# A change to a kernel

A Trainium2 kernel in raw Bass for eight cores. Each change is traced through the code before it is run; then its result is given, and at the end why.

## The inputs

The reference program's inputs, by name, type and shape, before any split over the cores:

~~~text
L0_attn_hidden_states: float32 [8, 512, 128]
L0_attn_Wq: float32 [128, 128]
L0_attn_Wk: float32 [128, 128]
L0_attn_Wv: float32 [128, 128]
L0_attn_Wb: float32 [128, 4]
L0_attn_conv_w_q: float32 [128, 4]
L0_attn_conv_w_k: float32 [128, 4]
L0_attn_conv_w_v: float32 [128, 4]
L0_attn_fir_short_w: float32 [4, 32, 5]
L0_attn_fir_long_w: float32 [4, 32, 64]
L0_attn_mlp_w1: float32 [144, 128]
L0_attn_mlp_b1: float32 [128]
L0_attn_mlp_w2: float32 [128, 4]
L0_attn_mlp_b2: float32 [4]
L0_attn_logit_temp: float32 [1]
L0_attn_conv_res_logit: float32 [4]
L0_attn_rms_w: float32 [32]
L0_attn_Wo: float32 [128, 128]
L0_ffn_W_r: float32 [128, 128]
L0_ffn_W_k: float32 [128, 128]
L0_ffn_W_v: float32 [128, 128]
L0_ffn_mu_r: float32 [128]
L0_ffn_mu_k: float32 [128]
L1_attn_in_proj_w: float32 [512, 128]
L1_attn_conv1d_w: float32 [256, 1, 4]
L1_attn_conv1d_bias: float32 [256]
L1_attn_x_proj_w: float32 [96, 256]
L1_attn_dt_proj_w: float32 [256, 64]
L1_attn_dt_proj_b: float32 [256]
L1_attn_A_log: float32 [256, 16]
L1_attn_D: float32 [256]
L1_attn_conv1db_w: float32 [256, 1, 4]
L1_attn_conv1db_bias: float32 [256]
L1_attn_x_projb_w: float32 [96, 256]
L1_attn_dt_projb_w: float32 [256, 64]
L1_attn_dt_projb_b: float32 [256]
L1_attn_A_b_log: float32 [256, 16]
L1_attn_D_b: float32 [256]
L1_attn_out_proj_w: float32 [128, 256]
L1_attn_fft_conv_w: float32 [512, 512, 5]
L1_attn_fft_conv_b: float32 [512]
L1_ffn_integration_weight: float32 [128]
L1_ffn_mu: float32 [128]
L1_ffn_router_w1: float32 [128, 32]
L1_ffn_router_b1: float32 [32]
L1_ffn_router_w2: float32 [32, 8]
L1_ffn_router_b2: float32 [8]
L1_ffn_halt_w1: float32 [128, 32]
L1_ffn_halt_b1: float32 [32]
L1_ffn_halt_w2: float32 [32, 1]
L1_ffn_halt_b2: float32 [1]
L1_ffn_expert_w1: float32 [8, 256, 64]
L1_ffn_expert_b1: float32 [8, 64]
L1_ffn_expert_w2: float32 [8, 64, 384]
L1_ffn_expert_b2: float32 [8, 384]
L1_ffn_shared_w1: float32 [256, 64]
L1_ffn_shared_b1: float32 [64]
L1_ffn_shared_w2: float32 [64, 384]
L1_ffn_shared_b2: float32 [384]
L1_ffn_shared_weight: float32 []
L1_ffn_refine_w1: float32 [128, 256]
L1_ffn_refine_b1: float32 [256]
L1_ffn_refine_w2: float32 [256, 128]
L1_ffn_refine_b2: float32 [128]
~~~

## The kernel

This version passes the check below. Parts that the changes do not touch are left out, as marked.

~~~python
import concourse.bass as bass
from concourse import mybir
from contextlib import ExitStack
import numpy as np
F32 = mybir.dt.float32
BF16 = mybir.dt.bfloat16
ALU = mybir.AluOpType
ACT = mybir.ActivationFunctionType
AXX = mybir.AxisListType.X
B, L, D = 8, 512, 128
H, DK, CH = 4, 32, 32
NCH = L // CH
FIR_S, FIR_L = 5, 64
NS = 16
NT = L // 128
TAPS = 5
NF = L // 2 + 3
NC = NF + 4
NE, HE = 8, 64
# ... lines 20 to 25 stand in the diff
LN_EXP = "natural_log_exp_and_others"
SOFTPLUS = "softplus"
def shape_tables():
    p = np.arange(128)
    blk = (p[:, None] // 32 == p[None, :] // 32).astype(np.float32)
    i, j = p[:, None] % 32, np.arange(32)[None, :]
    t = {"ident": np.eye(128), "ones_mean": np.full((128, 128), 1 / 128), "head_ones": blk, "head_mean": blk / 32,
         "ident_st": (i == j)}
    for s in (1, 2, 4, 8):
        off = ((i // (2 * s) == j // (2 * s)) & (i // s % 2 == 1) & (j // s % 2 == 0)).astype(np.float32)
        t[f"level{s}"] = off + (i == j) if s > 1 else -off.reshape(4, 32, 32).transpose(0, 2, 1).reshape(128, 32)
    t["row_low"], t["row_high"] = (p % 32 < 16), (p % 32 >= 16)
    t["causal_st"], t["strict_st"] = (i <= j), (i < j)
    sel = np.zeros((128, 4, 16))
    for s in range(4):
        for h in range(4):
            sel[32 * h:32 * h + 32, s, 4 * s + h] = 1 / 32
    t["stat_sel"] = sel.reshape(128, 64)
    prob = np.zeros((128, 4, 128))
    for h in range(4):
        for k in range(4):
            prob[4 * h + k, k, 32 * h:32 * h + 32] = 1
    t["prob_sel"] = prob.reshape(128, 512)
    t["floor"] = np.tile(np.array([0.08, 0.08, 0, 0]), (128, 4))
    t["dec"] = np.tile(np.arange(8, 0, -1.0), (128, 1))
    wsel = np.zeros((128, 2, 128))
    wsel[16, 0], wsel[17, 1] = 1, 1
    t["wsel"] = wsel.reshape(128, 256)
    return {k: np.asarray(v, np.float32).reshape(128, -1) for k, v in t.items()}
def dft_tables():
    k = np.arange(L)
    a = 2 * np.pi * ((k[:, None] * k[None]) % L) / L
    time = np.stack([np.cos(a), np.sin(a)])[:, :, :NF].reshape(2, NT, 128, NF).transpose(2, 0, 1, 3)
# ... lines 59 to 90 left out
REPS = ((73, 74), (76, 77), (78, 79), (81, 82), (10, 11), (12, 13), (14, 15), (16, 17))
# ... lines 92 to 94 left out
class Sems(dict):
    def __init__(self, nc, stack, stage):
        self.nc, self.stack, self.stage = nc, stack, stage
    def __missing__(self, name):
        self[name] = self.stack.enter_context(self.nc.semaphore(f"{self.stage}_{name}"))
# ... lines 100 to 117 left out
class Mem:
    def __init__(self, nc, ctx):
# ... lines 120 to 123 left out
        self.eye = sb("identities", [128, 160], BF16)
# ... lines 125 to 130 left out
        self.ones = sb("ones_mean", [128, 128])[:, :]
# ... lines 132 to 140 left out
        self.loads = Sems(nc, ctx, "loaded")
# ... lines 142 to 146 left out
        self.ps = [ctx.enter_context(nc.psum_tensor(f"ps{i}", [128, 512], F32)) for i in range(8)]
# ... lines 148 to 153 left out
    def s(self, i):
        return self.work[:, i, :]
# ... lines 156 to 158 left out
class Half:
    def __init__(self, m, h):
        self.m, self.h_no, self.L, self.NT = m, h, L // 2, NT // 2
        self.cols = slice(self.L * h, self.L * h + self.L)
        self.ones, self.small, self.sel, self.W, self.T = m.ones, m.small, m.sel, m.W, m.T
        self.xd, self.hd = m.xd[:, self.cols], m.hd[:, self.cols]
        self.ps = [m.ps[4 * h + i % 4][:, 0:self.L] for i in range(8)]
    def s(self, i):
        return self.m.work[:, i, self.cols]
SM = {"temp": 0, "res": 1, "pconst": 5, "sw": 21, "omsw": 22, "A": 23, "one_mu_r": 87, "one_mu_k": 88}
COMPUTE = ("tensor", "vector", "scalar", "gpsimd")
def emit(eng, parts):
    due = [(next(p, None), i, p) for i, p in enumerate(parts)]
    due = [x for x in due if x[0] is not None]
    while due:
        _, i, p = due.pop(due.index(min(due, key=lambda x: x[:2])))
# ... lines 175 to 177 left out
class Stream:
    def __init__(self, *stages, pace=1.0):
        self.stages, self.pace = stages, pace
        self.engines = [e for e in COMPUTE if any(e in progs for _, (_, progs) in stages)]
    def program(self, engine, eng, sems, met):
        for i, (start, (_, progs)) in enumerate(self.stages):
            if i and engine in self.engines:
                yield start
                eng.drain().then_inc(met, 1)
                eng.wait_ge(met, i * len(self.engines))
                if isinstance(sems[i], StageSems):
                    eng.drain()
                if isinstance(sems[i - 1], StageSems) and engine == "gpsimd":
                    eng.sem_clear(sems[i - 1].numbers())
            elif i and engine in progs:
                yield start
                eng.wait_ge(met, i * len(self.engines))
                if isinstance(sems[i], StageSems):
                    eng.drain()
            if engine in progs:
                for t in progs[engine](eng, sems[i]):
                    yield start + self.pace * t
def stage_sems(nc, stack, stream, count):
    if "gpsimd" not in stream.engines or len(stream.stages) == 1:
        return [Sems(nc, stack, name) for _, (name, _) in stream.stages]
    pools = [[stack.enter_context(nc.semaphore(f"pool{side}_{i}")) for i in range(count)] for side in range(2)]
    return [StageSems(pools[i % 2]) for i in range(len(stream.stages))]
def run_block(nc, *streams):
    streams = [x if isinstance(x, Stream) else Stream((0, x)) for x in streams]
    with ExitStack() as st:
        sems = [stage_sems(nc, st, x, STAGE_SEMS) for x in streams]
        mets = [st.enter_context(nc.semaphore(f"stage_met_{i}")) for i in range(len(streams))]
        with nc.Block() as block:
            for engine, open_ in (("sync", block.sync), ("tensor", block.tensor), ("vector", block.vector),
                                  ("scalar", block.scalar), ("gpsimd", block.gpsimd)):
                if any(engine in progs for x in streams for _, (_, progs) in x.stages):
                    open_(lambda eng, engine=engine: emit(eng, [x.program(engine, eng, sems[i], mets[i]) for i, x in enumerate(streams)]))
# ... lines 215 to 229 stand in the diff
    v.wait_ge(S["ln_mean"], 1)
    nc.vector.tensor_tensor(m.s(scr[0]), x, m.ps[banks[0]][:, :], ALU.subtract).then_inc(S["ln_centred"], 1)
    yield 7
    v.wait_ge(S["ln_centred"], 1)
    v.wait_ge(S["ln_rstd"], 1)
    nc.vector.tensor_tensor(h, m.s(scr[0]), m.s(scr[2]), ALU.mult).then_inc(S["h_ready"], 1)
def ln_scalar(nc, a, S, m, scr, banks):
    nc.scalar.preload_act_table_set(LN_EXP)
    yield 2
    a.wait_ge(S["ln_centred"], 1)
    nc.scalar.activation(m.s(scr[1]), m.s(scr[0]), ACT.Square).then_inc(S["ln_squared"], 1)
    yield 4
    a.wait_ge(S["ln_var"], 1)
    nc.scalar.activation(m.s(scr[2]), m.ps[banks[1]][:, :], ACT.Ln, bias=m.small[:, 120:121]).then_inc(S["ln_log"], 1)
    yield 5
    a.wait_ge(S["ln_log"], 1)
    nc.scalar.activation(m.s(scr[2]), m.s(scr[2]), ACT.Exp, scale=-0.5).then_inc(S["ln_rstd"], 1)
TAPS_AT, PREP_AT, BASIS_AT = DWORK + 25, DWORK + 28, DWORK + 30
def prep_of(m):
    return m.work[:, PREP_AT:PREP_AT + 2, :].rearrange("p a n -> p (a n)")
def load_all(sp, m, d):
    two = lambda slot: m.work[:, slot:slot + 2, :].rearrange("p a n -> p (a n)")
    n = m.loads
    sp.dma_start(m.x[:, :], d["x"].rearrange("o c t -> (o c) t")).then_inc(n["x"], 16)
    sp.dma_start(prep_of(m)[:, 0:640], d["prep"]).then_inc(n["prep"], 16)
    sp.dma_start(m.work[:, TAPS_AT:TAPS_AT + 3, :], d["taps"].rearrange("p (a n) -> p a n", a=3)).then_inc(n["taps"], 16)
    sp.dma_start(m.t[:, :], d["tab"]).then_inc(n["tables"], 16)
    at = WAT["fir_l"][0]
    for j in range(SHIFTS):
        src = d["w"][:, at + SHIFTS - 1 - j:at + FIR_L - j].rearrange("(q c) k -> c q k", q=4)
        sp.dma_start(raw_taps(m)[32 * j:32 * j + 32, :, 0:FIR_L - SHIFTS + 1], src).then_inc(n["tap_weights"], 16)
    sp.dma_start(m.w[:, 0:W_FIRST], d["w"][:, 0:W_FIRST]).then_inc(n["w_first"], 16)
# ... lines 262 to 275 left out
def constants(nc, m):
# ... lines 277 to 341 left out
    def gpsimd(g, S):
        yield 0
        g.wait_ge(m.loads["tables"], 16)
        nc.gpsimd.tensor_copy(m.eye[:, 0:128], m.T("ident"))
        nc.gpsimd.tensor_copy(m.eye[:, 128:160], m.T("ident_st")).then_inc(m.marks["identities"], 1)
        nc.gpsimd.tensor_copy(m.sel[:, 0:8, :].rearrange("p q (r c) -> p (q r) c", c=32), m.T("ident_st").unsqueeze(2).to_broadcast([128, 32, 32]))
        experts = m.sel[:, 8:15, :].rearrange("p n (e c) -> p (n e) c", e=2)
        for to, first in ((0, 0), (7, 9)):
            nc.gpsimd.tensor_copy(experts[:, to:to + 7, :], m.T("ident")[:, first:first + 7].unsqueeze(2).to_broadcast([128, 7, 64]))
# ... lines 351 to 359 left out
STREAM_ABS, STREAM_SQ = (65, 80, 29, 30), (66, 81, 82, 32)
ST = 31
MEAN_PS, SQ_PS, ABS_PS, HID_PS = 5, 7, 6, (1, 2, 4, 0)
# ... lines 363 to 410 left out
def stream_stat(nc, m, what, s, first=0, end=L, start=False, stop=False):
    bank, row, src = {"mean": (MEAN_PS, 0, streams_of(m)[s]), "sq": (SQ_PS, 32, m.s(STREAM_SQ[s])), "abs": (ABS_PS, 64, m.s(STREAM_ABS[s]))}[what]
    return nc.tensor.matmul(m.ps[bank][row:row + 16, first:end], m.T("stat_sel")[:, 16 * s:16 * s + 16], src[:, first:end], start=start, stop=stop)
def hidden(nc, m, h, first=0, end=L):
    return nc.tensor.matmul(m.ps[HID_PS[h]][:, first:end], m.W("W1x"), m.h[:, first:end], start=(first == 0), stop=False)
def st_over_chunks(mask):
    return mask.unsqueeze(1).to_broadcast([128, NCH, 32])
def l0_inputs(nc, m, d):
# ... lines 419 to 431 left out
    def tap_weights(g, S):
# ... lines 433 to 435 left out
        for q in range(4):
            nc.gpsimd.tensor_tensor(stacked_taps(m)[:, q, 0:FIR_GROUPS, :], m.T("ident_st").unsqueeze(1).to_broadcast([128, FIR_GROUPS, 32]),
                                    weights[:, q, :].unsqueeze(2).to_broadcast([128, FIR_GROUPS, 32]), ALU.mult).then_inc(m.marks["tap_weights"], 1)
    def tensor(pe, S):
        yield 0
        yield from ln_tensor(nc, pe, S, m, m.x[:, :], (0, 1, 2), (0, 1), loaded=16)
# ... lines 442 to 457 left out
    def scalar(a, S):
        yield 0
        yield from ln_scalar(nc, a, S, m, (0, 1, 2), (0, 1))
# ... lines 461 to 478 left out
    def vector(v, S):
        yield 0
        link = linker(v, S["chain"])
        nc.vector.memset(m.ones, 1 / 128)
# ... lines 483 to 487 left out
        nc.vector.memset(m.small[:, 122:123], 1.0).then_inc(S["zeros"], 1)
        for t in ln_vector(nc, v, S, m, m.x[:, :], m.h, (0, 1, 2), (0, 1)):
            yield t
            if t == 7:
                v.wait_ge(m.loads["prep"], 16)
                v.wait_ge(m.loads["taps"], 16)
                for p in (2, 0, 1):
                    nc.vector.tensor_tensor(m.qkvw[:, p, :, :], prep_of(m)[:, 128 * p:128 * p + 128].unsqueeze(1).to_broadcast([128, 4, 128]),
# ... lines 496 to 527 left out
def l0_delta(nc, m):
    cols = lambda n: slice(32 * n, 32 * n + 32)
    GRP = NCH // 2
# ... lines 531 to 542 left out
    gmask = lambda name: m.T(name).unsqueeze(1).to_broadcast([128, GRP, 32])
    state = lambda n: m.s(ST_ALL)[:, cols(n)]
    halves = lambda bank: m.ps[bank][:, :].rearrange("p (a t) -> p a t", a=2)
# ... lines 546 to 550 left out
    eye, eye_st = m.eye[:, 0:128], m.eye[:, 128:160].unsqueeze(1).to_broadcast([128, GRP, 32])
    def tensor(pe, S):
# ... lines 553 to 559 left out
        def stacked(bank, slot, rhs, g):
            for n in chunks(g):
                last = by_head(m.ps[bank][:, cols(n)], slot, n, rhs[:, cols(n)])
            return last
        def paired(bank, slot, rhs, g):
            for n in chunks(g):
                last = by_head(halves(bank)[:, :, cols(n % GRP)], slot, n, rhs[:, :, cols(n)])
            return last
        def identity(g):
            nc.tensor.matmul(m.ps[Z_PS[g]][:, gcol(g)], eye, eye_st, start=True, stop=False)
        def by_blocks(bank, blocks, rhs, g):
            for n in chunks(g):
                last = nc.tensor.matmul(halves(bank)[:, :, cols(n % GRP)], blocks[:, n, :, :], rhs[:, :, cols(n)], start=True, stop=True)
            return last
        def added(bank, slot, rhs, g):
            for n in chunks(g):
                for h in range(H):
                    q = slice(DK * h, DK * h + DK)
                    last = nc.tensor.matmul(m.ps[bank][q, cols(n)], m.s(slot)[q, cols(n)], rhs[q, cols(n)], start=False, stop=(n == chunks(g)[-1]))
# ... lines 579 to 813 left out
def l0_gate(nc, m):
# ... lines 815 to 822 left out
    b16 = lambda ap: ap.unsqueeze(2).to_broadcast([128, 16, 4])
    def tensor(pe, S):
        yield 0
        stream_stat(nc, m, "mean", D_STREAM, stop=True).then_inc(S["mean"], 1)
        pe.wait_ge(S["squared"], 1)
        stream_stat(nc, m, "sq", D_STREAM, stop=True).then_inc(S["sq_sum"], 1)
        pe.wait_ge(S["abs"], 1)
        stream_stat(nc, m, "abs", D_STREAM, stop=True).then_inc(S["abs_sum"], 1)
        for h in range(4):
            yield 16 + 2.2 * h
            if h == 0:
                pe.wait_ge(S["root"], 1)
                pe.wait_ge(S["magnitude"], 1)
                pe.wait_ge(S["stats"], 2)
            nc.tensor.matmul(m.ps[HID_PS[h]][:, :], m.W("W1s")[:, 128 * h:128 * h + 128], m.s(ST), start=False, stop=True).then_inc(S["hid"], 1)
        for h in range(4):
            yield 26 + 0.7 * h
            pe.wait_ge(S["gelu"], h + 1)
            for t in range(NT):
                c = 16 * t + 4 * h
                last = nc.tensor.matmul(m.ps[LOGIT_PS][:, c:c + 4], m.s(HG + h)[:, 128 * t:128 * t + 128], m.W("W2"), start=True, stop=True)
        last.then_inc(S["logits"], 1)
        yield 32
        pe.wait_ge(S["probs"], 1)
        for t in range(NT):
            last = nc.tensor.transpose(m.ps[PROB_PS][0:16, 128 * t:128 * t + 128], pr[:, 16 * t:16 * t + 16], m.T("ident"))
        last.then_inc(S["probs_t"], 1)
        yield 34
        pe.wait_ge(S["probs_sb"], 1)
        for k in range(4):
            nc.tensor.matmul(m.ps[PB[k]][:, :], m.T("prob_sel")[0:16, 128 * k:128 * k + 128], m.s(PRT)[0:16, :], start=True, stop=True).then_inc(S["prob_bc"], 1)
        yield 42
        pe.wait_ge(S["o_sq"], 1)
        nc.tensor.matmul(m.ps[NORM_PS][:, :], m.T("head_mean"), m.s(T1), start=True, stop=True).then_inc(S["o_ms"], 1)
# ... lines 857 to 862 stand in the diff
        nc.scalar.activation(m.s(STREAM_ABS[D_STREAM]), streams[D_STREAM], ACT.Abs).then_inc(S["abs"], 1)
        a.wait_ge(S["mean"], 1)
        nc.scalar.activation(m.s(M2)[32:48, :], m.ps[MEAN_PS][0:16, :], ACT.Square).then_inc(S["mean_sq"], 1)
        a.wait_ge(S["sq_sum"], 1)
        nc.scalar.activation(m.s(ST)[96:112, :], m.ps[SQ_PS][32:48, :], ACT.Sqrt, scale=32.0).then_inc(S["root"], 1)
        a.wait_ge(S["abs_sum"], 1)
        nc.scalar.activation(m.s(ST)[64:80, :], m.ps[ABS_PS][64:80, :], ACT.Copy).then_inc(S["magnitude"], 1)
        nc.scalar.preload_act_table_set(GELU_TANH)
        for h in range(4):
            yield 18 + 2.2 * h
            a.wait_ge(S["hid"], h + 1)
            nc.scalar.activation(m.s(HG + h), m.ps[HID_PS[h]][:, :], ACT.Gelu, bias=m.W("b1")).then_inc(S["gelu"], 1)
        nc.scalar.preload_act_table_set(LN_EXP)
        yield 30
        a.wait_ge(S["shifted"], 1)
        nc.scalar.activation(pr, lg, ACT.Exp).then_inc(S["exp"], 1)
        yield 33
        a.wait_ge(S["probs_t"], 1)
        nc.scalar.activation(m.s(PRT)[0:16, :], m.ps[PROB_PS][0:16, :], ACT.Copy).then_inc(S["probs_sb"], 1)
        yield 41
        a.wait_ge(S["o"], 1)
        nc.scalar.activation(m.s(T1), m.s(O), ACT.Square).then_inc(S["o_sq"], 1)
        yield 43
        a.wait_ge(S["o_ms"], 1)
        nc.scalar.activation(m.s(T2), m.ps[NORM_PS][:, :], ACT.Ln, bias=m.small[:, 120:121]).then_inc(S["o_ln"], 1)
        a.wait_ge(S["o_ln"], 1)
        nc.scalar.activation(m.s(T2), m.s(T2), ACT.Exp, scale=-0.5).then_inc(S["o_rstd"], 1)
    def vector(v, S):
        yield 0
        link = linker(v, S["chain"])
        yield 13
        v.wait_ge(S["mean_sq"], 1)
# ... lines 895 to 899 left out
        v.wait_ge(S["logits"], 1)
        link(nc.vector.scalar_tensor_tensor(j4(lg), j4(m.ps[LOGIT_PS][:, 0:64]), m.small[:, 0:1], m.small[:, 98:102].unsqueeze(1).to_broadcast([128, 16, 4]), ALU.mult, ALU.add))
        link(nc.vector.tensor_reduce(mx, j4(lg), AXX, ALU.max))
        nc.vector.tensor_tensor(j4(lg), j4(lg), b16(mx), ALU.subtract).then_inc(S["shifted"], 1)
        yield 31
        v.wait_ge(S["exp"], 1)
        link(nc.vector.tensor_reduce(rs, j4(pr), AXX, ALU.add))
        link(nc.vector.reciprocal(rs, rs))
        link(nc.vector.scalar_tensor_tensor(j4(pr), j4(pr), 1.0 - 2.0 * 0.08, b16(rs), ALU.mult, ALU.mult))
        pc = m.small[:, 5:21].unsqueeze(1).to_broadcast([128, 4, 16])
        t16 = lambda ap: ap.rearrange("p (t k) -> p t k", t=4)
        nc.vector.tensor_tensor(t16(pr), t16(pr), pc, ALU.add).then_inc(S["probs"], 1)
        yield 35
        v.wait_ge(S["prob_bc"], 1)
        link(nc.vector.tensor_tensor(m.s(O), streams[0], m.ps[PB[0]][:, :], ALU.mult))
        for k in range(1, 4):
            yield 35 + 1.5 * k
            v.wait_ge(S["prob_bc"], k + 1)
            link(nc.vector.tensor_tensor(m.s(T2), streams[k], m.ps[PB[k]][:, :], ALU.mult))
            add = nc.vector.tensor_tensor(m.s(O), m.s(O), m.s(T2), ALU.add)
            if k < 3:
                link(add)
        add.then_inc(S["o"], 1)
        yield 47
        v.wait_ge(S["o"], 1)
        v.wait_ge(S["o_rstd"], 1)
        nc.vector.scalar_tensor_tensor(m.s(T2), m.s(O), m.W("rms"), m.s(T2), ALU.mult, ALU.mult).then_inc(S["o_norm"], 1)
        yield 49
        v.wait_ge(S["proj"], 1)
        nc.vector.tensor_tensor(m.x[:, :], m.x[:, :], m.ps[PROJ_PS][:, :], ALU.add)
    return "gate", {"tensor": tensor, "vector": vector, "scalar": scalar}
def l0_ffn(nc, m):
# ... lines 932 to 953 stand in the diff
        yield 15
        v.wait_ge(S["relu"], 1)
        nc.vector.tensor_tensor(m.s(K2), m.s(K), m.s(K), ALU.mult).then_inc(S["k_act"], 1)
        yield 17
        v.wait_ge(S["kv"], 1)
        v.wait_ge(S["r"], 1)
        nc.vector.scalar_tensor_tensor(m.s(R), m.s(R), 1.0, m.ps[4][:, :], ALU.add, ALU.mult).then_inc(S["rv"], 1)
        v.wait_ge(S["rv"], 1)
        nc.vector.scalar_tensor_tensor(m.x[:, :], m.s(R), 0.5, m.x[:, :], ALU.mult, ALU.add)
    return "ffn", {"tensor": tensor, "vector": vector, "scalar": scalar}
C_PC = 3
C_ZS, C_ROWS = 8, 10
C_X1 = (4, 5, 6, 7)
SKIP = 29
C_XT, C_XP, C_T = 18, 20, 23
C_ACC = 33
C_CREP, C_H, C_DBU, C_HC = 0, (4, 5, 31, 80), (22, 75, 6, 7), 23
C_XC = (18, 19, 20, 21)
C_YQ, C_U = 35, 35
YW = NC + 4
def channel_spectra(m):
    return m.work[:, C_YQ:C_YQ + 3, :].rearrange("p a n -> p (a n)")[:, 0:4 * YW].rearrange("p (k n) -> p k n", k=4)
C_TH = (2, 32)
ROW_ORDER = [2 * e + k for k in range(2) for e in range(2)]
def load_rows(sp, m, q):
    i, b, buf = ROW_ORDER[q // 4], q % 4, q % len(REPS)
    at = C_ROWS + 2 * i
    src = m.work[32 * b:32 * b + 32, at:at + 2, :].rearrange("p a n -> p (a n)") if q < 4 else m.rows[i, 32 * b:32 * b + 32, :]
    pair = m.work[:, REPS[buf][0]:REPS[buf][1] + 1, :].rearrange("p a n -> p (a n)")
    for r in range(4):
        sp.dma_start(pair[32 * r:32 * r + 32, :], src).then_inc(m.moved[f"in{buf}"], 16)
delta_of = lambda m, i: m.s(C_ROWS + 2 * i)
du_of = lambda m, i: m.s(C_ROWS + 2 * i + 1)
CONV_Q = {"odd": ((3, 4), (0, 1, 2)), "even": ((0, 1, 2), (3, 4))}
UNIT_PS = (6, 7)
def conv_products(m, o, part):
    yq, col = channel_spectra(m), slice(128 * o, 128 * o + 128)
    near = lambda q, k: m.combos[:, q - 1, k, :] if q else yq[:, k, 2:2 + NC]
    return [(m.fw[:, (2, 1, 0, 3, 4)[q], k, col], near(q, k)) for k in range(4) for q in CONV_Q[part][k // 2]]
def row_parts(nc, m, e):
    pc = m.work[0:32, C_PC, :].bitcast(BF16).rearrange("p (e n) -> p e n", e=2)[:, e, :]
    below = lambda q: m.work[32 * q:32 * q + 32, C_PC, :].bitcast(BF16).rearrange("p (e n) -> p e n", e=2)[:, e, :]
    full, rest, mid = x_dbl_of(m, e)[0:32, :], m.mixw[0:32, :, :].rearrange("p a n -> p (a n)"), m.inp_basis[0:32, :].bitcast(BF16)
    yield nc.gpsimd.tensor_copy(pc, full)
    yield nc.gpsimd.tensor_tensor(rest, full, pc, ALU.subtract)
    yield nc.gpsimd.tensor_copy(mid, rest)
    yield nc.gpsimd.tensor_tensor(rest, rest, mid, ALU.subtract)
    yield nc.gpsimd.tensor_copy(below(1), mid)
    yield nc.gpsimd.tensor_copy(below(2), rest)
x_dbl_of = lambda m, e: m.h if e else m.s(C_T + 8)
def l1_inputs(nc, m):
    XZ_PS, XT_PS, XDBL_PS, DT_PS, DFT_PS = (2, 3, 4, 0), (1, 2), (3, 1), (2, 7, 4, 3), (5, 6, 5, 6)
    xp = m.work[:, C_XP:C_XP + 3, :].rearrange("p a n -> p (a n)")[:, 0:2 * (L + 8)].rearrange("p (k n) -> p k n", k=2)
    xt = m.work[:, C_XT:C_XT + 2, :].rearrange("p a n -> p (a n)")
    i4 = [(e, k) for e in range(2) for k in range(2)]
    yq, xt4 = channel_spectra(m), xt.rearrange("p (t c) -> p t c", t=NT)
    def near(r):
        y = yq[:, 2 * r:2 * r + 2, :]
        return [(m.combos[:, q, 2 * r:2 * r + 2, :], y[:, :, 2 + off:2 + off + NC], y[:, :, 2 - off:2 - off + NC], op)
# ... lines 1013 to 1019 stand in the diff
        yield 12
        for t in range(NT):
            if t == 2:
                pe.wait_ge(S["xz_used"], 1)
            last = nc.tensor.matmul(m.ps[XT_PS[t // 2]][:, 256 * (t % 2):256 * (t % 2) + 256], m.h[:, 128 * t:128 * t + 128],
                                    m.inp_basis[:, :], start=True, stop=True)
        last.then_inc(S["xt"], 1)
        yield 17
        pe.wait_ge(m.loads["dft"], 16)
        pe.wait_ge(S["xt_sb"], 2)
        def spectrum(i):
            if i >= 2:
                pe.wait_ge(S["spectra"], i - 1)
            for t in range(NT):
                last = nc.tensor.matmul(m.ps[DFT_PS[i]][:, 0:NF], xt4[:, t, 128 * (i % 2):128 * (i % 2) + 128], m.dft[:, i // 2, t, :],
                                        start=(t == 0), stop=(t == NT - 1))
            last.then_inc(S["dft"], 1)
        def x_dbl(e):
            for k in range(2):
                pe.wait_ge(S["x1"], 2 * e + k + 1)
                last = nc.tensor.matmul(m.ps[XDBL_PS[e]][:, :], m.W("xproj")[:, 256 * e + 128 * k:256 * e + 128 * k + 128], m.s(C_X1[2 * e + k]),
                                        start=(k == 0), stop=(k == 1))
            last.then_inc(S["xdbl"], 1)
        def dt(e):
            pe.wait_ge(S["xd"], e + 1)
            for i in (2 * e, 2 * e + 1):
                nc.tensor.matmul(m.ps[DT_PS[i]][:, :], m.W("dtproj")[:, 128 * i:128 * i + 128], x_dbl_of(m, e), start=True, stop=True).then_inc(S["dt"], 1)
        spectrum(0)
        x_dbl(0)
        spectrum(1)
        pe.wait_ge(S["xz_used"], 4)
        dt(0)
# ... lines 1052 to 1062 left out
    def scalar(a, S):
        yield 0
        yield from ln_scalar(nc, a, S, m, (0, 1, 2), (0, 1))
# ... lines 1066 to 1108 left out
    def vector(v, S):
# ... lines 1110 to 1115 left out
        yield from ln_vector(nc, v, S, m, m.x[:, :], m.h, (0, 1, 2), (0, 1))
# ... lines 1117 to 1183 left out
def l1_core(nc, m):
# ... lines 1185 to 1189 left out
    DA_PS, B_PS, C_PS, SUM_PS, OUT_PS, POWER_PS = (0, 1), (2, 3), 4, 5, 6, 7
    TILE_COUNT, GROUP = 64, 4
    GROUPS = TILE_COUNT // GROUP
# ... lines 1193 to 1200 left out
    loaded = lambda i: (m.moved[f"in{rep_no(i) % len(REPS)}"], 64 * (rep_no(i) // len(REPS) + 1))
# ... lines 1202 to 1209 left out
    bank = lambda i: m.ps[UNIT_PS[i % 2]]
# ... lines 1211 to 1228 left out
    HALF_SUM = TILE_COUNT // 2 + 6
# ... lines 1230 to 1232 left out
    c_copied = lambda i: i % GROUP == 2 and i // GROUP + 1 < GROUPS
# ... lines 1234 to 1239 left out
    def plan():
# ... lines 1241 to 1246 left out
        after = {("leave", u_): [("unit", u_)] for u_ in range(len(units))}
# ... lines 1248 to 1263 left out
        for i in range(TILE_COUNT):
# ... lines 1265 to 1302 left out
    def tensor(pe, S):
        yield 0
        def b_rows(g):
            _, e, ng, _ = tile_of(GROUP * g)
            if e:
                pe.wait_ge(S["row_parts"], 1)
            if g >= 2:
                pe.wait_ge(S["dbu"], GROUP * (g - 1))
            nc.tensor.matmul(m.ps[B_PS[g % 2]][:, :], m.sel[0:96, ng, :], pc[0:96, e, :], start=True, stop=True).then_inc(S["b_rows"], 1)
        def c_rows(g):
            _, e, ng, _ = tile_of(GROUP * g)
            if g:
                pe.wait_ge(S["c_sb"], g)
            nc.tensor.matmul(m.ps[C_PS][:, :], m.sel[0:96, 4 + ng, :], pc[0:96, e, :], start=True, stop=True).then_inc(S["c_rows"], 1)
# ... lines 1317 to 1329 left out
                last = nc.tensor.matmul(m.ps[POWER_PS][:, :], m.T("ident"), sq(2 * k + j), start=(j == 0), stop=(j == 1))
            last.then_inc(S["power"], 1)
        def add(g):
            if g in (0, GROUPS // 2):
                skip(int(g > 0))
            for i in range(GROUP * g, GROUP * g + GROUP):
                if i < TILE_COUNT - 1:
                    pe.wait_ge(S["hc"], i + 1)
                else:
                    pe.wait_ge(S["hc_last"], 1)
                q = slice(32 * (i % 4), 32 * (i % 4) + 32)
                nc.tensor.matmul(m.ps[SUM_PS][q, :], m.T("ident_st"), hc(i), start=False, stop=(i % 32 >= 28)).then_inc(S["summed"], 1)
        b_rows(0)
        c_rows(0)
        for i in range(TILE_COUNT):
            g = i // GROUP
            if i % GROUP == 0 and g + 1 < GROUPS:
                b_rows(g + 1)
                c_rows(g + 1)
            for unit, first, end in at["pieces"][i]:
                kind = units[unit][0]
                if first == 0 and unit >= 2:
                    pe.wait_ge(S["unit_out"], unit - 1)
                if kind == "chan":
                    pe.wait_ge(S["xc"], end)
                if kind == "time":
                    pe.wait_ge(S["unit_out"], CHAN + end)
                ps = products(unit)
                for j in range(first, end):
                    last = nc.tensor.matmul(bank(unit)[:, 0:width[kind]], ps[j][0], ps[j][1], start=(j == 0), stop=(j == len(ps) - 1))
                if end == len(ps):
                    last.then_inc(S["unit"], 1)
            for what, k in at["tensor"][i]:
# ... lines 1363 to 1368 stand in the diff
                project(k, sq(2 * k), first=(k == 0))
                if k:
# ... lines 1371 to 1380 stand in the diff
            a.wait_ge(S["c_rows"], g + 1)
            if g >= 2:
                a.wait_ge(S["hc"], GROUP * (g - 1))
            nc.scalar.activation(m.s(C_CREP + g % 2), m.ps[C_PS][:, :], ACT.Copy).then_inc(S["c_sb"], 1)
        def leave(i):
            kind, p, b = units[i]
            w = width[kind]
            a.wait_ge(S["unit"], i + 1)
            bias = {}
            if kind == "chan":
                out = u[:, p, :]
            elif b == "odd":
                out = m.s(C_TH[p % 2])[:, 0:w]
                if kind == "conv" and p >= 2:
                    a.wait_ge(S["xc"], p - 1)
                if kind == "time":
                    a.wait_ge(S["xc"], 4)
                    if p >= 2:
                        a.wait_ge(S["combined"], 4 + p - 1)
            else:
                out = xc(p)[:, 0:w]
                if kind == "conv":
                    bias = {"bias": m.W("fftb")[:, p:p + 1]}
            nc.scalar.activation(out, bank(i)[:, 0:w], ACT.Identity if bias else ACT.Copy, **bias).then_inc(S["unit_out"], 1)
        def tanh(p):
            a.wait_ge(S["combined"], p + 1)
            nc.scalar.activation(m.s(C_TH[p % 2]), xc(p), ACT.Tanh, scale=0.5).then_inc(S["tanh"], 1)
        def gate(p):
            a.wait_ge(S["tanh"], p + 1)
            nc.scalar.activation(m.s(C_TH[p % 2]), m.s(C_TH[p % 2]), ACT.Identity, bias=sm[:, 108:109], scale=0.5).then_inc(S["gated"], 1)
        def square(p):
            a.wait_ge(S["combined"], 4 + p + 1)
# ... lines 1413 to 1430 left out
        for i in range(TILE_COUNT):
# ... lines 1432 to 1434 left out
            if ng == 0:
                a.wait_ge(*loaded(i))
# ... lines 1437 to 1440 left out
            if c_copied(i):
                c_copy(i // GROUP + 1)
            for what, which in at["scalar"][i]:
                do[what](which)
    def vector(v, S):
        yield 0
        link = linker(v, S["chain"])
        def dbu(i):
            _, _, ng, _ = tile_of(i)
            v.wait_ge(S["b_rows"], i // GROUP + 1)
            if ng == 0:
                v.wait_ge(*loaded(i))
            if i >= len(C_DBU):
                v.wait_ge(S["h"], i - len(C_DBU) + 1)
            nc.vector.tensor_tensor(dbu_of(i), m.s(pair_of(i)[1]), m.ps[B_PS[i // GROUP % 2]][:, :], ALU.mult).then_inc(S["dbu"], 1)
        dbu(0)
        for i in range(TILE_COUNT):
            if i + 1 < TILE_COUNT:
                dbu(i + 1)
            _, e, _, _ = tile_of(i)
# ... lines 1461 to 1466 left out
            if i == HALF_SUM:
                v.wait_ge(S["summed"], TILE_COUNT // 2)
                nc.vector.tensor_tensor(m.s(C_ACC), m.s(C_ZS), m.ps[SUM_PS][:, :], ALU.mult).then_inc(S["y"], 1)
            for _, k in at["vector"][i]:
# ... lines 1471 to 1474 left out
        last = TILE_COUNT - 1
        v.wait_ge(S["h"], last + 1)
        v.wait_ge(S["c_sb"], GROUPS)
        v.wait_ge(S["summed"], last - 7)
        nc.vector.tensor_tensor(hc(last), h_of(last), m.s(C_CREP + (GROUPS - 1) % 2), ALU.mult).then_inc(S["hc_last"], 1)
        v.wait_ge(S["summed"], TILE_COUNT)
# ... lines 1481 to 1483 left out
    def gpsimd(g, S):
        yield 0
        link = linker(g, S["pool_chain"])
        def combine(j):
            unit = (CONV, TIME)[j // 4] + 2 * (j % 4) + 1
            kind, p, _ = units[unit]
# ... lines 1490 to 1502 left out
            nc.gpsimd.tensor_tensor(stat(4, k), stat(3, k), sm[:, 114 + k:115 + k], ALU.mult)
            link(nc.gpsimd.tensor_tensor(stat(5, k), stat(3, k), sm[:, 118 + k:119 + k], ALU.mult))
            nc.gpsimd.tensor_tensor(stat(6, k), stat(5, k), stat(0, k), ALU.mult).then_inc(S["rates"], 1)
        for k in range(2):
            nc.gpsimd.tensor_tensor(m.s(C_ACC + k), m.s(C_ACC + k), m.s(SKIP + k), ALU.add).then_inc(S["skip"], 1)
        parts = row_parts(nc, m, 1)
        do = {"join": combine, "xc": finish, "rates": rates}
        for i in range(TILE_COUNT):
            if i < TILE_COUNT - 1:
                g.wait_ge(S["h"], i + 1)
                g.wait_ge(S["c_sb"], i // GROUP + 1)
                if i >= 8:
                    g.wait_ge(S["summed"], i - 7)
                nc.gpsimd.tensor_tensor(hc(i), h_of(i), m.s(C_CREP + i // GROUP % 2), ALU.mult).then_inc(S["hc"], 1)
            if i in ROW_PARTS_AT:
                g.wait_ge(S["hc"], i + 1)
                if i < ROW_PARTS_AT[-1]:
                    link(next(parts))
                else:
                    next(parts).then_inc(S["row_parts"], 1)
                    g.wait_ge(S["row_parts"], 1)
            for what, which in at["pool"][i]:
                do[what](which)
    return "scan", {"sync": sync, "tensor": tensor, "vector": vector, "scalar": scalar, "gpsimd": gpsimd}
MASK, RF, HID, HM = DWORK, DWORK + 6, DWORK + 7, DWORK + 12
WGT = DWORK + 4
INT, VEL, HALT = DWORK + 16, DWORK + 17, DWORK + 18
SG, SA, SPT, XM, ACCV, TA = DWORK + 19, DWORK + 22, DWORK + 25, DWORK + 28, DWORK + 29, DWORK + 30
TOK, ONE_HOT = 71, 72
TILES = 4
D_LN = (XM, ACCV, TA)
MASK_BANKS = (4, 5, 6)
# ... lines 1535 to 1541 stand in the diff
    lower, upper, order = tok[:, 92:96], tok[:, 96:100], tok[:, 100:104]
    hot = m.s(ONE_HOT).bitcast(BF16)[:, 0:256].rearrange("p (t k) -> p t k", k=64)
    second = hot.rearrange("p t (g k) -> p t g k", g=2)[:, :, :, 8:16]
    dec_twice = m.T("dec").unsqueeze(1).unsqueeze(1).to_broadcast([128, NT, 2, 8])
    rb = m.s(ONE_HOT).bitcast(BF16)[:, 512:1024]
    e8 = lambda ap: ap.rearrange("p (t k) -> p t k", k=8)
    b8 = lambda ap: ap.unsqueeze(2).to_broadcast([128, NT, 8])
    dec = m.T("dec").unsqueeze(1).to_broadcast([128, NT, 8])
    eye = m.eye[:, 0:128]
    mask_bank = lambda i: m.ps[MASK_BANKS[i % len(MASK_BANKS)]]
    marks = m.marks
    def tensor(pe, S):
# ... lines 1554 to 1562 stand in the diff
        def expert_hidden(i):
            nc.tensor.matmul(m.ps[E1_B[i]][:, :], m.W("e1")[:, 128 * i:128 * i + 128], m.hd, start=True, stop=True).then_inc(S["hid"], 1)
        expert_hidden(0)
        for h in range(2):
            pe.wait_ge(marks["hidden"], h + 1)
            for t in (2 * h, 2 * h + 1):
                last = nc.tensor.matmul(m.ps[LOGIT_B][:, 8 * t:8 * t + 8], m.s(HID)[:, 128 * t:128 * t + 128], m.W("rw2"), start=True, stop=True)
# ... lines 1570 to 1575 stand in the diff
        def masks(i):
            if i >= len(MASK_BANKS):
                pe.wait_ge(marks["masks"], i - len(MASK_BANKS) + 1)
            nc.tensor.matmul(mask_bank(i)[:, :], m.sel[0:32, 8 + i, :], rb[0:32, :], start=True, stop=True).then_inc(S["mask"], 1)
# ... lines 1580 to 1585 stand in the diff
                    c = 256 * r + 128 * t
                    last = nc.tensor.matmul(m.ps[ROUTE_B][:, c:c + 128], wt[:, r, 2 * h + t:2 * h + t + 1].to_broadcast([128, 128]), m.T("ident"), start=True, stop=True)
            last.then_inc(S["w_bc"], 1)
        pe.wait_ge(S["routes_low"], 1)
        for i in range(3):
            masks(i)
        nc.tensor.matmul(m.ps[HALT_B][:, :], m.W("hw2"), m.s(HID), start=True, stop=True).then_inc(S["halt_lin"], 1)
        for i in (3, 4):
            masks(i)
        pe.wait_ge(S["weights"], 1)
        pe.wait_ge(marks["routes"], 1)
        spread_weights(0)
        for i in (5, 6):
            masks(i)
        yield W_AT
        pe.wait_ge(marks["weights"], 1)
        spread_weights(1)
    def scalar(a, S):
        yield 0
        nc.scalar.preload_act_table_set(LN_EXP)
        for h, v in enumerate(halves):
            a.wait_ge(S["ln_centred"], h + 1)
            nc.scalar.activation(v.s(D_LN[1]), v.s(D_LN[0]), ACT.Square).then_inc(S["ln_squared"], 1)
        for h, v in enumerate(halves):
            a.wait_ge(S["ln_var"], h + 1)
            nc.scalar.activation(v.s(D_LN[2]), m.ps[VAR_B[h]][:, v.cols], ACT.Ln, bias=m.small[:, 120:121]).then_inc(S["ln_log"], 1)
            a.wait_ge(S["ln_log"], h + 1)
            nc.scalar.activation(v.s(D_LN[2]), v.s(D_LN[2]), ACT.Exp, scale=-0.5).then_inc(S["ln_rstd"], 1)
        nc.scalar.preload_act_table_set(GELU_TANH)
        for h, v in enumerate(halves):
            a.wait_ge(S["hid"], h + 1)
            nc.scalar.activation(v.s(HID), m.ps[M1_B[h]][:, v.cols], ACT.Gelu, bias=m.W("m1b")).then_inc(marks["hidden"], 1)
        for i in range(4):
            a.wait_ge(S["hid"], i + 3)
            nc.scalar.activation(m.s(HID + 1 + i), m.ps[E1_B[i]][:, :], ACT.Gelu, bias=m.W("e1b")[:, i:i + 1]).then_inc(marks["hidden"], 1)
# ... lines 1621 to 1623 left out
        nc.scalar.activation(m.s(RF)[0:64, :], m.ps[ROUTE_B][0:64, :], ACT.Copy).then_inc(marks["routes"], 1)
        for i in range(7):
            if i == 4:
                a.wait_ge(S["halt_lin"], 1)
                nc.scalar.activation(m.s(HALT), m.ps[HALT_B][:, :], ACT.Tanh, bias=m.small[:, 113:114], scale=0.5).then_inc(marks["halted"], 1)
            a.wait_ge(S["mask"], i + 1)
            nc.scalar.activation(mask(m, i), mask_bank(i)[:, :], ACT.Copy).then_inc(marks["masks"], 1)
    def vector(v_, S):
# ... lines 1632 to 1635 left out
        for h, v in enumerate(halves):
            v_.wait_ge(S["ln_mean"], h + 1)
            nc.vector.tensor_tensor(v.s(D_LN[0]), v.xd, m.ps[MEAN_B[h]][:, v.cols], ALU.subtract).then_inc(S["ln_centred"], 1)
# ... lines 1639 to 1643 left out
        link(nc.vector.tensor_tensor(e8(lg), e8(m.ps[LOGIT_B][:, 0:8 * NT]), m.W("rb2").unsqueeze(1).to_broadcast([128, NT, 8]), ALU.add))
# ... lines 1645 to 1655 left out
        nc.vector.tensor_tensor(second, dec_twice, upper.unsqueeze(2).unsqueeze(3).to_broadcast([128, NT, 2, 8]), ALU.is_equal).then_inc(S["one_hot"], 1)
# ... lines 1657 to 1661 left out
        nc.vector.tensor_copy(rb[0:32, :], m.ps[ROUTE_B][0:32, :]).then_inc(S["routes_low"], 1)
# ... lines 1663 to 1666 left out
        for h, v in enumerate(halves):
            yield STEPS_AT + 1.0 if h == 0 else W_AT + 0.9
            v_.wait_ge(S["w_bc"], h + 1)
            nc.vector.tensor_scalar(m.work[:, WGT:WGT + 2, v.cols], m.ps[ROUTE_B][:, :].rearrange("p (r n) -> p r n", r=2), m.small[:, 22:23], None, ALU.mult).then_inc(marks["weights"], 1)
# ... lines 1671 to 1688 left out
def l1_steps(nc, m, out_dram):
# ... lines 1690 to 1693 left out
    bank = lambda i: m.ps[i % TILES]
    HALT_TILE = 5
    before = (0, len(OUTS[0]))
# ... lines 1697 to 1702 left out
    def tensor(pe, S):
        for it in range(2):
            if it:
                yield at(1, "hid")
                pe.wait_ge(S["stepped"], 1)
                for i in range(5):
                    if i >= TILES:
                        pe.wait_ge(S["gelu"], i - TILES + 1)
                    for k in range(2):
                        w = m.W("m1")[:, 128 * k:128 * k + 128] if i == 0 else m.W("e1")[:, 512 * k + 128 * (i - 1):512 * k + 128 * i]
                        last = nc.tensor.matmul(bank(i)[:, :], w, src[k], start=(k == 0), stop=(k == 1))
                    last.then_inc(S["hid"], 1)
                pe.wait_ge(S["gelu"], HALT_TILE % TILES + 1)
                nc.tensor.matmul(bank(HALT_TILE)[:, :], m.W("hw2"), m.s(HID), start=True, stop=True).then_inc(S["halt_lin"], 1)
            for i, (what, s) in enumerate(OUTS[it]):
# ... lines 1718 to 1738 left out
                if s == 0:
                    last = nc.tensor.matmul(bank(i)[:, :], m.W("s2")[:, c:c + 128], m.s(HID), start=True, stop=True)
                else:
# ... lines 1742 to 1745 left out
                    for t in range(s - 1, s + 2):
                        pe.wait_ge(S["masked"], 8 * it + t + 1 + 4 * (s - 1))
                        last = nc.tensor.matmul(bank(i)[:, :], m.W("e2")[:, 384 * t + c:384 * t + c + 128], m.s(h + t), start=(s == 1 and t == 0), stop=(s == 2 and t == 3))
                    if s == 1:
                        for r in range(2):
                            rows = slice(32 * r, 32 * r + 32)
                            nc.tensor.matmul(bank(i + r)[:, :], m.W("e2b")[rows, 384 * r + c:384 * r + c + 128], m.s(RF)[rows, :], start=(r == 1), stop=False)
                        pe.wait_ge(S["masked"], 8 * it + 5)
                        for r in (1, 0):
                            rows, at_chunk = slice(64 * r, 64 * r + 64), 384 * (3 - 3 * r) + c
                            last = nc.tensor.matmul(bank(i + r)[:, :], m.W("e2")[rows, at_chunk:at_chunk + 128], m.s(HM + 3)[rows, :], start=False, stop=(r == 0))
# ... lines 1757 to 1766 left out
    def scalar(a, S):
        for it in range(2):
            if it:
                yield at(1, "hid") + 0.9
                for i in range(5):
                    a.wait_ge(S["hid"], i + 1)
                    nc.scalar.activation(m.s(HID + i), bank(i)[:, :], ACT.Gelu, bias=m.W("m1b") if i == 0 else m.W("e1b")[:, i - 1:i]).then_inc(S["gelu"], 1)
                a.wait_ge(S["halt_lin"], 1)
                nc.scalar.activation(m.s(HALT), bank(HALT_TILE)[:, :], ACT.Tanh, bias=m.small[:, 113:114], scale=0.5).then_inc(S["halt"], 1)
            yield at(it, "b") + 0.55
            nc.scalar.preload_act_table_set(SOFTPLUS)
            for s in range(3):
                a.wait_ge(S["ctrl"], before[it] + s + 1)
                bias = {"bias": m.W("s2b")[:, 1:2]} if s == 0 else {}
                nc.scalar.activation(m.s(SPT + s), bank(s)[:, :], ACT.Softplus, **bias).then_inc(S["softplus"], 1)
            nc.scalar.preload_act_table_set(GELU_TANH)
            for i, (what, s) in enumerate(OUTS[it]):
                if what != "b":
# ... lines 1785 to 1787 left out
                    nc.scalar.activation(m.s(place[what] + s), bank(i)[:, :], ACT.Tanh, scale=0.5, **bias).then_inc(S["sig"], 1)
# ... lines 1789 to 1938 left out
def lay_out(inputs, np):
# ... lines 1940 to 1944 left out
    z = lambda *s: np.zeros(s, np.float32)
# ... lines 1946 to 1963 left out
    both = lambda a, b: np.stack([C(a), C(b)])
# ... lines 1965 to 2004 left out
    arrays = {"w": np.concatenate([w[name].reshape(128, -1) for name, _ in WEIGHTS], 1)}
# ... lines 2006 to 2017 left out
def kernel(**inputs):
    import numpy as _np
    import concourse.bacc as _bacc
    from concourse import mybir as _mybir
    from concourse.bass_utils import run_bass_kernel_spmd as _run
# ... lines 2023 to 2032 left out
~~~

## The check

Each version is built for the chip and then run in the instruction-level simulator with its race detector on. The run must end, and the outputs must be finite and agree with the reference within bounds. A version can fail by a data race, a semaphore race, a deadlock, NaN or inf, wrong values, a read of memory that it has not written, or a refusal by the build. The simulator fills memory that was never written with NaN and refuses most reads of bytes that still belong to an earlier tile.

## Change 1, to the kernel above

~~~diff
--- before.py
+++ after.py
@@ -20,6 +20,7 @@
 PAD = 4
 DWORK = 39
 SP_CAP = 40.0
+LOAD_FILL = 0
 STAGE_SEMS = 38
 GELU_TANH = "gelu_and_others"
 SQRT = "sqrt_and_others"
@@ -215,15 +216,27 @@
         nums = [x.num for group in sems for S in group for x in (S.pool if isinstance(S, StageSems) else S.values())] + [x.num for x in mets]
         nc.gpsimd.sem_clear(range(min(nums), max(nums) + 1))
         nc.all_engine_barrier()
-def ln_tensor(nc, pe, S, m, x, scr, banks, loaded=0):
+def idle_products(nc, m, bank, k):
+    for _ in range(k):
+        nc.tensor.matmul(m.ps[bank][:, :], m.eye[:, 0:128], m.eye[:, 0:128].unsqueeze(1).to_broadcast([128, 4, 128]), start=True, stop=True)
+def ln_tensor(nc, pe, S, m, x, scr, banks, loaded=0, between=(0, 0), idle=6):
+    def fill(k):
+        if loaded:
+            for _ in range(k):
+                nc.tensor.matmul(m.ps[idle][:, 0:128], m.ones, m.ones, start=True, stop=True)
+        else:
+            idle_products(nc, m, idle, k)
     yield 0
     if loaded:
+        pe.wait_ge(S["zeros"], 1)
+        fill(LOAD_FILL)
         pe.wait_ge(m.loads["x"], 16)
-        pe.wait_ge(S["zeros"], 1)
     nc.tensor.matmul(m.ps[banks[0]][:, :], m.ones, x, start=True, stop=True).then_inc(S["ln_mean"], 1)
+    fill(between[0])
     yield 3
     pe.wait_ge(S["ln_squared"], 1)
     nc.tensor.matmul(m.ps[banks[1]][:, :], m.ones, m.s(scr[1]), start=True, stop=True).then_inc(S["ln_var"], 1)
+    fill(between[1])
     yield 8
 def ln_vector(nc, v, S, m, x, h, scr, banks):
     yield 1
@@ -857,6 +870,7 @@
         yield 48
         pe.wait_ge(S["o_norm"], 1)
         nc.tensor.matmul(m.ps[PROJ_PS][:, :], m.W("Wo"), m.s(T2), start=True, stop=True).then_inc(S["proj"], 1)
+        idle_products(nc, m, 0, 3)
     def scalar(a, S):
         yield 0
         nc.scalar.activation(m.s(STREAM_SQ[D_STREAM]), streams[D_STREAM], ACT.Square).then_inc(S["squared"], 1)
@@ -932,22 +946,24 @@
     R, K, K2 = 3, 4, 5
     def tensor(pe, S):
         yield 0
-        yield from ln_tensor(nc, pe, S, m, m.x[:, :], (0, 1, 2), (0, 1))
+        yield from ln_tensor(nc, pe, S, m, m.x[:, :], (0, 1, 2), (0, 1), between=(4, 14))
         pe.wait_ge(S["h_ready"], 1)
-        for i in range(2):
+        for i in (1, 0):
             nc.tensor.matmul(m.ps[2 + i][:, :], m.mixw[:, 2 * i, :], m.h, start=True, stop=False)
             nc.tensor.matmul(m.ps[2 + i][:, :], m.mixw[:, 2 * i + 1, :], m.hp[:, PAD - 1:PAD - 1 + L], start=False, stop=True).then_inc(S["rk"], 1)
+        idle_products(nc, m, 6, 4)
         yield 16
         pe.wait_ge(S["k_act"], 1)
         nc.tensor.matmul(m.ps[4][:, :], m.W("Wvf"), m.s(K2), start=True, stop=True).then_inc(S["kv"], 1)
+        idle_products(nc, m, 6, 4)
     def scalar(a, S):
         yield 0
         yield from ln_scalar(nc, a, S, m, (0, 1, 2), (0, 1))
         yield 11
         a.wait_ge(S["rk"], 1)
+        nc.scalar.activation(m.s(K), m.ps[3][:, :], ACT.Relu).then_inc(S["relu"], 1)
+        a.wait_ge(S["rk"], 2)
         nc.scalar.activation(m.s(R), m.ps[2][:, :], ACT.Tanh, scale=0.5).then_inc(S["r"], 1)
-        a.wait_ge(S["rk"], 2)
-        nc.scalar.activation(m.s(K), m.ps[3][:, :], ACT.Relu).then_inc(S["relu"], 1)
     def vector(v, S):
         yield 0
         yield from ln_vector(nc, v, S, m, m.x[:, :], m.h, (0, 1, 2), (0, 1))
@@ -1013,7 +1029,7 @@
                 for q, (off, op) in enumerate([(o, op) for op in (ALU.add, ALU.subtract) for o in (1, 2)])]
     def tensor(pe, S):
         yield 0
-        yield from ln_tensor(nc, pe, S, m, m.x[:, :], (0, 1, 2), (0, 1))
+        yield from ln_tensor(nc, pe, S, m, m.x[:, :], (0, 1, 2), (0, 1), between=(4, 6))
         pe.wait_ge(S["h_ready"], 1)
         for k in range(4):
             nc.tensor.matmul(m.ps[XZ_PS[k]][:, :], m.W("inp")[:, 128 * k:128 * k + 128], m.h, start=True, stop=True).then_inc(S["xz"], 1)
@@ -1363,6 +1379,9 @@
                 if what == "power":
                     power(k)
                     continue
+                if i >= TILE_COUNT - GROUP:
+                    pe.wait_ge(S["c_sb"], GROUPS)
+                    idle_products(nc, m, C_PS, 8)
                 if k == 0:
                     pe.wait_ge(S["unit_out"], len(units))
                 pe.wait_ge(S["branch"], k + 1)
@@ -1371,10 +1390,16 @@
                     pe.wait_ge(S["y"], 1)
                     project(0, m.s(C_ACC))
             if i % GROUP == 2 and g:
+                if g == GROUPS - 1:
+                    pe.wait_ge(S["c_sb"], GROUPS)
+                    idle_products(nc, m, C_PS, 6)
                 add(g - 1)
+        idle_products(nc, m, C_PS, 5)
         add(GROUPS - 1)
+        idle_products(nc, m, C_PS, 3)
         pe.wait_ge(S["y"], 2)
         project(1, m.s(C_ACC + 1), last=True).then_inc(S["proj"], 1)
+        idle_products(nc, m, C_PS, 5)
     def scalar(a, S):
         yield 0
         def c_copy(g):
@@ -1535,7 +1560,7 @@
 def mask(m, i):
     return m.work[:, MASK + i // 2, :].bitcast(BF16)[:, 512 * (i % 2):512 * (i % 2) + 512]
 def l1_route(nc, m, halves):
-    MEAN_B, VAR_B, M1_B, E1_B, LOGIT_B, HALT_B, ROUTE_B = (5, 0), (6, 1), (7, 2), (3, 4, 0, 1), 6, 3, 7
+    MEAN_B, VAR_B, M1_B, E1_B, LOGIT_B, HALT_B, ROUTE_B, IDLE_B = (5, 0), (6, 1), (7, 2), (3, 4, 0, 1), 6, 3, 7, 4
     tok = m.s(TOK)
     lg, mx, m2, eq = tok[:, 0:32], tok[:, 32:36], tok[:, 36:40], tok[:, 40:72]
     picked, apart, wt = (tok[:, 72:76], tok[:, 88:92]), tok[:, 76:80], tok[:, 80:88].rearrange("p (r t) -> p r t", r=2)
@@ -1554,9 +1579,11 @@
         yield 0
         for h, v in enumerate(halves):
             nc.tensor.matmul(m.ps[MEAN_B[h]][:, v.cols], m.ones, v.xd, start=True, stop=True).then_inc(S["ln_mean"], 1)
+        idle_products(nc, m, IDLE_B, 4)
         for h, v in enumerate(halves):
             pe.wait_ge(S["ln_squared"], h + 1)
             nc.tensor.matmul(m.ps[VAR_B[h]][:, v.cols], m.ones, v.s(D_LN[1]), start=True, stop=True).then_inc(S["ln_var"], 1)
+            idle_products(nc, m, IDLE_B, (1, 4)[h])
         for h, v in enumerate(halves):
             pe.wait_ge(S["h_ready"], h + 1)
             nc.tensor.matmul(m.ps[M1_B[h]][:, v.cols], m.W("m1")[:, 0:128], v.hd, start=True, stop=True).then_inc(S["hid"], 1)
@@ -1570,6 +1597,7 @@
         last.then_inc(S["logits"], 1)
         for i in range(1, 4):
             expert_hidden(i)
+        idle_products(nc, m, M1_B[0], 11)
         yield 12
         pe.wait_ge(S["one_hot"], 1)
         pe.wait_ge(marks["hidden"], 6)
@@ -1580,6 +1608,7 @@
         for t in range(NT):
             last = nc.tensor.matmul(m.ps[ROUTE_B][0:64, 128 * t:128 * t + 128], hot[:, t, :], eye, start=True, stop=True)
         last.then_inc(S["routes"], 1)
+        idle_products(nc, m, M1_B[0], 3)
         def spread_weights(h):
             for r in range(2):
                 for t in range(2):
~~~

### Trace

1. Hunks in order:
 - `LOAD_FILL = 0`.
 - `idle_products`: k matmuls of `m.eye` against itself, filling a 512-column bank.
 - `ln_tensor`: the two load waits are swapped, with fills into bank 6.
 - gate: 3 idles into bank 0 after `proj`.
 - ffn: `between=(4, 14)`, the rk order becomes (1, 0), 4+4 idles go into bank 6, and scalar does Relu before Tanh.
 - l1_inputs: `between=(4, 6)`, bank 6.
 - l1_core: idles into `C_PS` = 4 with new waits on `c_sb` >= 16.
 - l1_route: `IDLE_B = 4` takes 4, 1 and 4 idles, then `M1_B[0]` takes 11 and later 3.

2. Operand legality. Is a [128,512] output with a [128,4,128] broadcast moving operand acceptable? `identity(g)` already pairs a flat output slice with `eye_st`, a [128, GRP, 32] broadcast of the same bf16 tensor. The output is 512 fp32 = 2048 bytes, one bank. K=128 and M=128, both operands are bf16 in SBUF and the output is F32 in PSUM. That is legal.

3. Who writes `m.eye` first? gpsimd copies both parts in `constants` and increments `marks["identities"]`. `l0_delta` multiplies with `eye`; its wait is in left-out lines. The first new reader is in gate. In `l0_inputs` `ln_tensor` is called with `loaded=16`, so `fill` would use `m.ones`, and both counts there are 0. Nothing is issued before the identities exist.

4. `ln_tensor` wait order: `zeros` >= 1 then `x` >= 16, where it was the other way round. `zeros` comes from a vector memset at the start of its program, which does not need PE. Both waits still precede the mean product, so this closes.

5. Gate: PE waits `o_norm`, then projects, then writes bank 0 three times. Does anyone still read bank 0? `HID_PS[3]` is 0; its Gelu comes before `logits`, long before `o_norm`. Any `PB` bank was consumed before `o`, and `NORM_PS` before `o_rstd`. The remaining reader is the final add from `PROJ_PS`, whose number is left out, so a clash there can be neither shown nor excluded.

6. ffn swap. Trip 1 has i=1: it writes bank 3 from mixw 2 and 3, and `rk`=1. Trip 2 has i=0: bank 2, `rk`=2. Scalar waits `rk`>=1 and reads bank 3 into K, then waits `rk`>=2 and reads bank 2 into R. PE matmuls complete in program order, so the counts match the banks. Vector waits `relu` before K and `r` before R; both names are kept.

7. ffn idles in bank 6: this stage uses banks 0, 1, 2, 3 and 4. Bank 6 was `ABS_PS` in gate, read by scalar there. If the two are stages of one stream, the change of stage drains every compute engine and waits on `met`. No printed ffn reader touches bank 6.

8. l1_inputs: 4 then 6 idles in bank 6 before `h_ready`. `DFT_PS` holds 6, but `spectrum(1)` comes later on the same PE queue with start=True, and matmuls land in issue order. No reader exists in between.

9. l1_core, bank 4. The only printed users are `c_rows` (write) and `c_copy` (read). New waits ask `c_sb` >= 16. Copy 0 lies in left-out lines; `c_copied(i)` holds for i = 2, 6, ..., 58 and gives groups 1 to 15, so the total reaches 16 with it. The last read of bank 4 is therefore complete before any idle.
 Could the wait cycle? Copy 15 needs `c_rows`=16, issued by PE at i=56, and `hc` >= 56. Tile 55's `hc` needs `summed` >= 48, which is reached by add(11) at PE i=50. Scalar has to reach i=58. The earliest new PE wait is at i=60, after those producers. The plan's entries are left out, but no printed dependency points forward.
 Tile 62 (g=15) waits the same value before add(14). The idles after the loop are covered by that wait in queue order. `SUM_PS` = 5 and `OUT_PS` = 6 are untouched, so their accumulation bits stay.

10. l1_route, first part. `IDLE_B` = 4. The means are in 5 and 0, the variances in 6 and 1. `E1_B[1]` = 4 is written later on PE, and its Gelu waits `hid` >= 4. No reader of bank 4 exists yet.

11. l1_route, 11 idles in `M1_B[0]`. `M1_B = (7, 2)`, so this is bank 7. It held the first half's hidden product, read by the Gelu that increments `marks["hidden"]` to 1. PE passed `pe.wait_ge(marks["hidden"], h + 1)` for h=0 and h=1 in the logit loop before these idles. The read is over, so this block is ordered.

12. l1_route, 3 idles after `routes`. The line is again `idle_products(nc, m, M1_B[0], 3)`, bank 7. The same assignment gives `ROUTE_B` = 7. Just before it, PE runs t = 0..3, writing `m.ps[ROUTE_B][0:64, 128*t:128*t+128]`: columns 0-127, then 128-255, 256-383 and 384-511. The last one increments `S["routes"]`. The idles then write all 128 partitions and all 512 columns of bank 7.
 Who reads the route result? Vector: `nc.vector.tensor_copy(rb[0:32, :], m.ps[ROUTE_B][0:32, :]).then_inc(S["routes_low"], 1)`. Scalar: `nc.scalar.activation(m.s(RF)[0:64, :], m.ps[ROUTE_B][0:64, :], ACT.Copy).then_inc(marks["routes"], 1)`.
 Is there a PE wait between the route products and the idles? None: `pe.wait_ge(S["routes_low"], 1)` stands after the definition of `spread_weights`, below the idles, and `pe.wait_ge(marks["routes"], 1)` stands further down. The idles carry no increment, and PE then blocks on `routes_low`. The readers' own waits are partly left out, but they cannot be released by anything PE issues after that block without a deadlock.

13. Consequence of step 12. The reads of bank 7 on partitions 0-31 and 0-63 are unordered with three PE writes to the same bytes. The Trainium skill's PSUM page states that TensorE writing and another engine reading the same bank and quadrant collide, with no hardware arbitration. Were the writes to land first, `rb` and `RF` would hold identity rows instead of the routes. The later idea that bank 7 is merely a spent M1 bank holds for step 11 only, since `ROUTE_B` has reclaimed it here.

14. Weighing. The unknown in step 5 rests on an unseen bank number. The `C_PS`, bank 6 and `IDLE_B` uses close by waits or queue order. The certain fault is the three idle products into bank 7 behind `S["routes"]`. Wrong routes could follow, but the race detector should report the missing order whatever the timing. The forecast is a data race on PSUM bank 7 in the route stage.

Verdict before the run: it fails with a data race (chance of passing: 3 in 100).

### Result

The version failed with a data race.

~~~text
PsumBankConflict: PSUM bank conflict (core 0): DVE READ(ps7) and the earlier PE WRITE(ps7) both use PSUM bank 7, partitions 0-31, and nothing orders them: the earlier instruction is PE instruction #1173 and engine DVE is only synchronized with PE instructions through #1170.
Prior Instruction I-3518 :  PE Matmult out=[dt.float32@ps7_set:[[512, 128], [1, 512]]] in=[dt.bfloat16@identities_set:[[160, 128], [0, 4], [1, 128]], dt.bfloat16@identities_set:[[160, 128], [1, 128]]] start_tensor_calc=True stop_tensor_calc=True tile_size=(128, 128) tile_position=(0, 0) 
Current Instruction I-3844 : DVE TensorCopy wait:S[route_routes]>=1 out=[dt.bfloat16@work_set+74240:[[84992, 32], [1, 512]]] in=[dt.float32@ps7_set:[[512, 32], [1, 512]]]  update:S[route_routes_low]++1
~~~

## Trying a fix

Step 12 found it: PE #1171 to #1173 are the three idles, #1170 the last product behind `route_routes`, and the DVE TensorCopy feeds `routes_low`. The idles need a bank without a pending reader: `IDLE_B` = 4 qualifies, since `marks["hidden"]` >= 6 retired its Gelu.

~~~diff
--- before.py
+++ after.py
@@ -1609,5 +1609,5 @@
             last = nc.tensor.matmul(m.ps[ROUTE_B][0:64, 128 * t:128 * t + 128], hot[:, t, :], eye, start=True, stop=True)
         last.then_inc(S["routes"], 1)
-        idle_products(nc, m, M1_B[0], 3)
+        idle_products(nc, m, IDLE_B, 3)
         def spread_weights(h):
             for r in range(2):
~~~

Bank 7 is no longer written between `S["routes"]` and its two readers. In bank 4, `masks(0)` follows the idles on the same queue with start=True, and its scalar reader waits for `S["mask"]`. The printed parts of `l1_steps` use banks 0 to 3 for the first half and banks 4 to 7 for the second, whose PE writes to bank 4 come later on the same queue. No count changes. The remaining risks are the unseen `PROJ_PS` against bank 0 and left-out readers of a filled bank; the run got as far as the route stage, so these weigh little. Chance of passing: 90 in 100.

The patched version passed the check.

The run confirms that moving the three idles to bank 4 removes the conflict; the patched version was not run on a chip. This cures the fault: no idle overwrites the routes, and no wait is added. All three idles stay, so nothing of the change is given up. The 11 idles in bank 7 stay as they were, behind the Gelu wait, and the printed lines show no other place to mend. No run tested a hunk alone.

## Why change 1 failed

The rule is that a PE write must be ordered against every other engine's access to the same PSUM bank and quadrants, and that it may replace contents only after their last reader. The idles write all four quadrants of bank 7. It comes from the check's bank-conflict report, and the Trainium skill's PSUM page agrees: TensorE and another engine on one bank and quadrant collide without arbitration. Before the change, the next PE write to bank 7 was in `spread_weights(0)`, behind the waits on `routes_low` and `marks["routes"]`. On a chip the fault is real as well: it can give an error status, bad reads, or identity rows in place of routes (not run).

The trace in hindsight. The forecast was right, and step 12 decided it. One side claim in step 12 is too broad: it says neither reader can be released by anything PE issues after its wait on `routes_low`. That holds for the vector copy, which raises `routes_low`. PE issues `masks(0)` to `masks(2)` and the halt product before any wait that depends on the scalar copy, so a left-out scalar wait on one of those would not deadlock. The forecast does not need it. The count in step 9 holds: copies at i = 2 to 58 are 15, plus copy 0 makes 16. Steps 3, 5, 9 and 12 leaned partly on left-out lines: the wait in `l0_delta`, the number of `PROJ_PS`, copy 0 and the plan's entries, and the readers' waits. The message settles the last for DVE, `wait:S[route_routes]>=1`. The patched version keeps the gate, ffn and `C_PS` idles, so the simulator raised nothing there; the chip is not run.

To carry over. When filler matmuls are added to a PSUM bank through a stage's old name, resolve every alias of that bank number at that point, and check that PE is ordered after every other engine's access to the quadrants it writes, the readers of the newest contents included, and not only after the reader of the first contents.
